# A change to a kernel

A Trainium2 kernel in Tile for eight cores. Each change is traced through the code before it is run; then its result is given, and at the end why.

## The inputs

From the reference program:

~~~python
kernel_name = 'mk_seq_postln_d2_jaxref_r8_027044'
~~~

The reference program's inputs, by name, type and shape, before any split over the cores:

~~~text
L0_attn_hidden_states: bfloat16 [8, 256, 128]
L0_attn_Wq: bfloat16 [256, 128]
L0_attn_Wk: bfloat16 [256, 128]
L0_attn_Wv: bfloat16 [1024, 128]
L0_attn_Wo: bfloat16 [128, 1024]
L0_attn_g_weight: bfloat16 [64]
L0_ffn_gate_w: bfloat16 [2, 128]
L0_ffn_w1: bfloat16 [2, 128, 512]
L0_ffn_b1: bfloat16 [2, 512]
L0_ffn_w2: bfloat16 [2, 512, 128]
L0_ffn_b2: bfloat16 [2, 128]
L0_ffn_sw1: bfloat16 [128, 512]
L0_ffn_sb1: bfloat16 [512]
L0_ffn_sw2: bfloat16 [512, 128]
L0_ffn_sb2: bfloat16 [128]
L1_attn_W_qkv: bfloat16 [128, 384]
L1_attn_W_o: bfloat16 [128, 128]
L1_ffn_Wg: bfloat16 [8, 128]
L1_ffn_W1: bfloat16 [8, 256, 128]
L1_ffn_W2: bfloat16 [8, 256, 128]
L1_ffn_W3: bfloat16 [8, 128, 256]
~~~

## The kernel

This version passes the check below.

~~~python
import numpy as np
from concourse.mybir import DependencyClass, DependencyInfo, DependencyReason
from concourse import mybir
import concourse.bass as bass
F32 = mybir.dt.float32
F16 = mybir.dt.float16
F32R = mybir.dt.float32r
BF16 = mybir.dt.bfloat16
AF = mybir.ActivationFunctionType
ALU = mybir.AluOpType
AX = mybir.AxisListType
EPS = 1e-5
FILL = 0.7
SC = float(1.0 / np.sqrt(8.0))
ALL8 = ("core_a", "core_b", "hbm")
class Op:
    __slots__ = ("eng", "dur", "calls", "outs", "ins", "preds", "succs", "prio", "idx", "lat")
ESZ = {F32: 4, F32R: 4, F16: 2, BF16: 2}
def _box(ap):
    ps_, pn = ap.ap[0]
    sz = ESZ[ap.dtype]
    p0, f0 = divmod(ap.offset, ps_) if ps_ else (0, ap.offset)
    ext = sum((n - 1) * st for st, n in ap.ap[1:])
    return ap.tensor.name, p0, p0 + pn, f0 * sz, (f0 + ext + 1) * sz
def _psum(ap):
    return ap.tensor.name.startswith("bank")
def _n(ap):
    return int(np.prod([n for _, n in ap.ap[1:]]))
class Recorder:
    LAT = {"PE": 200, "ACT": 170, "DVE": 170, "Pool": 170, "SP": 0}
    def __init__(self, tc, nc):
        self.tc, self.nc = tc, nc
        self.ops, self.open = [], None
        self.avail, self.dummy = {}, None
    def add(self, eng, dur, call, outs, ins, lat=None):
        if self.open is not None and eng == "PE":
            o = self.open
            if o.calls:
                o.dur += dur
                o.calls.append(call)
                o.outs += outs
                o.ins += ins
                return
        else:
            o = Op()
        o.eng, o.dur, o.calls, o.outs, o.ins = eng, dur, [call], list(outs), list(ins)
        o.lat = self.LAT[eng] if lat is None else lat
        o.idx = len(self.ops)
        self.ops.append(o)
    def group(self):
        rec = self
        class Group:
            def __enter__(self):
                rec.open = Op()
                rec.open.calls = []
            def __exit__(self, *a):
                rec.open = None
        return Group()
    def table(self, name):
        self.add("ACT", 1283, lambda: self.nc.scalar.preload_act_table_set(name), ["table"], [], 0)
    def send(self, k, dst, src, cc):
        def call():
            inc = cc.remote_dma_broadcast_einops(dst, src, remote_sem=cc.sems[k], repeat="R p f -> S p R f")
            cc.wait_inc(cc.sems[k], inc, acquire=[dst])
        self.add("Pool", 1000, call, [dst], [src], 5500 if k == 0 else 1000)
    def proxy(self, eng):
        rec = self
        real = {"PE": self.nc.tensor, "ACT": self.nc.scalar, "DVE": self.nc.vector, "Pool": self.nc.gpsimd,
                "SP": self.nc.sync}[eng]
        class Proxy:
            def __getattr__(self, name):
                f = getattr(real, name)
                def call(*a, **kw):
                    aps = [x for x in [*a, *kw.values()] if hasattr(x, "tensor") and hasattr(x, "ap")]
                    out, ins = aps[0], aps[1:]
                    rec.add(eng, rec.cost(eng, name, out, ins), lambda: f(*a, **kw),
                            [] if eng == "SP" else [out], ins + (["table"] if eng == "ACT" else []))
                return call
        return Proxy()
    def cost(self, eng, name, out, ins):
        ptr = sum(_n(x) == 1 and x.dtype == F32 for x in ins[1:])
        if eng == "PE":
            lhs, rhs = (ins[0], ins[1]) if name == "matmul" else (ins[1], ins[0])
            n = _n(rhs) if name == "matmul" else 128
            conc = 4 if lhs.ap[0][1] <= 32 or _n(lhs) <= 32 else 2 if _n(lhs) == 64 else 1
            return (n * 0.516 + (66 if lhs.dtype == F32R else 0)) / conc
        if eng == "ACT":
            return (51 if _psum(ins[0]) else 93) + 0.833 * _n(out) + 93 * ptr
        if eng == "DVE":
            if name == "memset":
                return 60 + 0.5 * _n(out)
            small = all(ESZ[x.dtype] == 2 for x in [out, *ins] if _n(x) > 1)
            ps = any(_psum(x) for x in ins)
            n = _n(ins[0]) if name in ("bn_stats", "max") else _n(out)
            f = 1.04
            if small:
                f = 0.52 if ps or name == "tensor_tensor" else 0.26
                if name == "scalar_tensor_tensor":
                    f = 1.04
            return 65 + f * n + 60 * ptr
        if eng == "Pool":
            if _n(out) == 1:
                return 500 if name == "tensor_tensor" else 175
            return 95 + (2.0 if name == "tensor_tensor" else 0.9) * _n(out)
        return 400
    def link(self):
        hist = {}
        for o in self.ops:
            preds = {}
            def need(p, data):
                if p is o:
                    return
                if p.eng == o.eng:
                    w = 0 if o.eng == "PE" or not data else 130
                else:
                    w = p.lat if data else 60
                preds[p] = max(preds.get(p, 0), w)
            touched = [(k, (ap, 0, 128, 0, 1 << 20) if isinstance(ap, str) else _box(ap))
                       for k, aps in (("r", o.ins), ("w", o.outs)) for ap in aps]
            for k, x in touched:
                bank = x[0].startswith("bank")
                for p, pk, y in hist.get(x[0], ()):
                    if k == "r" and pk == "r":
                        continue
                    hit = x[1] < y[2] and y[1] < x[2] and x[3] < y[4] and y[3] < x[4]
                    if hit or (bank and k == "w"):
                        need(p, pk == "w")
            for k, x in touched:
                hist.setdefault(x[0], []).append((o, k, x))
            o.preds, o.succs = preds, {}
        for o in self.ops:
            for p, w in o.preds.items():
                p.succs[o] = w
        for o in reversed(self.ops):
            o.prio = o.dur + max([w + s.prio for s, w in o.succs.items()], default=0)
    def start0(self, o):
        return max([self.avail.get(x.tensor.name, 0) for x in o.ins if not isinstance(x, str)] + [0])
    def schedule(self):
        self.link()
        free = {"PE": 800, "ACT": 1600, "DVE": 300, "Pool": 5400, "SP": 7000}
        ready = {o: self.start0(o) for o in self.ops}
        left = {o: len(o.preds) for o in self.ops}
        cand = [o for o in self.ops if not left[o]]
        order, when = [], {}
        while cand:
            est = {o: max(free[o.eng], ready[o]) for o in cand}
            first = min(cand, key=lambda o: (est[o], -o.prio))
            lim = est[first] + 60
            best = max((o for o in cand if o.eng == first.eng and est[o] <= lim), key=lambda o: (o.prio, -o.idx))
            cand.remove(best)
            t0 = est[best]
            order.append((t0, free[best.eng], best))
            when[best] = t0
            end = t0 + best.dur
            free[best.eng] = end
            for s, w in best.succs.items():
                ready[s] = max(ready[s], end + w)
                left[s] -= 1
                if not left[s]:
                    cand.append(s)
        assert len(order) == len(self.ops)
        self.span = max(free.values())
        print("SPAN", self.span, {e: sum(o.dur for o in self.ops if o.eng == e) for e in free})
        order.sort(key=lambda x: x[0])
        return order
    def emit(self):
        with self.tc.manual_schedule():
            for t0, was, o in self.schedule():
                if o.eng == "PE" and t0 - was > 200 and t0 > 1500:
                    for _ in range(int((t0 - was - 100) * FILL / 66)):
                        self.dummy()
                for c in o.calls:
                    c()
def input_shard_spec():
    return {
        "L0_attn_hidden_states": (ALL8, None, None),
        "L1_ffn_W1": (ALL8, None, None),
        "L1_ffn_W2": (ALL8, None, None),
        "L1_ffn_W3": (ALL8, None, None),
    }
def _consts():
    import ml_dtypes
    bf = ml_dtypes.bfloat16
    p = np.arange(128)[:, None]
    c = np.arange(128)[None, :]
    ident = (p == c)
    ind = np.zeros((128, 256), np.float32)
    ind[:64, 128] = 1.0 / 256
    ind[64:, 129] = 1.0 / 256
    pm = np.zeros((128, 2), np.float32)
    par = (np.arange(128) % 32) // 16
    pm[:, 0] = par == 0
    pm[:, 1] = par == 1
    cum = np.where(c >= p, 1.0, 0.0).astype(bf)
    ca = np.concatenate([ident.astype(bf), pm.view(bf), cum, np.ones((128, 128), bf)], 1)
    m01 = np.where(c >= p, 1.0, 0.0).astype(np.float16)
    ch = np.concatenate([ident.astype(np.float16), m01], 1)
    selb = np.zeros((128, 4, 128), np.float32)
    for g in range(3):
        for cc in range(4):
            selb[32 * g + cc, cc, :] = 1.0
    cb = np.concatenate([ind, np.ones((128, 128), np.float32), selb.reshape(128, -1)], 1).astype(bf)
    gsel = np.zeros((128, 4, 128), np.float16)
    for rg in range(4):
        gsel[rg * 2, rg, :64] = 0.5
        gsel[rg * 2 + 1, rg, 64:] = 0.5
    kmask = np.zeros((128, 4, 128), np.float16)
    for j in range(4):
        kmask[(np.arange(128) % 32) // 8 == j, j, :] = 1.0
    onez = np.zeros((128, 4, 32), np.float16)
    for j in range(4):
        onez[:, j, 8 * j:8 * j + 8] = 1.0
    cg = np.concatenate([gsel.reshape(128, -1), kmask.reshape(128, -1), onez.reshape(128, -1)], 1)
    i = np.arange(128) % 8
    theta = 1.0 / (10000.0 ** ((i % 4) / 4.0))
    ang = np.arange(256)[None, :] * theta[:, None]
    C = np.cos(ang)
    Sn = np.sin(ang) * np.where(i < 4, -1.0, 1.0)[:, None]
    cf = np.concatenate([ident, C, Sn], 1).astype(np.float32)
    return ca, ch, cb, cg, cf
def kernel(tc, ins, outs):
    from contextlib import ExitStack
    nc = tc.nc
    out = outs[0]
    ca, ch, cb, cg, cf = _consts()
    ca_d = nc.inline_tensor(ca, name="cst_a")
    ch_d = nc.inline_tensor(ch, name="cst_h")
    cb_d = nc.inline_tensor(cb, name="cst_b")
    cg_d = nc.inline_tensor(cg, name="cst_g")
    cf_d = nc.inline_tensor(cf, name="cst_f")
    I = {k: v[:] for k, v in ins.items()}
    with ExitStack() as es:
        sb = es.enter_context(tc.sbuf_pool(name="sb", bufs=1))
        ps = es.enter_context(tc.psum_pool(name="ps", bufs=1))
        bank = [ps.tile([128, 512], F32, name=f"bank{i}") for i in range(8)]
        turn = [0, 0]
        R = Recorder(tc, nc)
        V, ACT, G, T, SP = R.proxy("DVE"), R.proxy("ACT"), R.proxy("Pool"), R.proxy("PE"), R.proxy("SP")
        def S(shape, dt, name):
            return sb.tile(shape, dt, name=name)
        def PB(t, shape, dt=F32):
            b = bank[turn[0] % 3] if t == 0 else bank[3 + turn[1] % 4]
            turn[t] += 1
            n = int(np.prod(shape[1:]))
            ap = b[:] if dt == F32 else b[:].bitcast(dt)
            ap = ap[0:shape[0], 0:n]
            return ap.rearrange("p (a b) -> p a b", a=shape[1]) if len(shape) == 3 else ap
        mm = T.matmul
        def bc3(ap, k):
            return ap.unsqueeze(1).broadcast_to([ap.shape[0], k, ap.shape[-1]])
        nc.scalar.preload_act_table_set("natural_log_exp_and_others")
        CA = S([128, 388], BF16, "CA")
        CH = S([128, 256], F16, "CH")
        CB = S([128, 896], BF16, "CB")
        CG = S([128, 1152], F16, "CG")
        CF = S([128, 512], F32, "CF")
        CI = S([128, 128], F32, "CI")
        xb = S([128, 2, 128], BF16, "xb")
        wq = S([128, 2, 128], BF16, "wq")
        wk = S([128, 2, 128], BF16, "wk")
        wv = S([128, 8, 128], BF16, "wv")
        wo = S([128, 1024], BF16, "wo")
        w1n = S([128, 2, 128], BF16, "w1n")
        w2n = S([128, 2, 128], BF16, "w2n")
        w3n = S([128, 256], BF16, "w3n")
        wf1 = S([128, 3, 512], BF16, "wf1")
        wf2 = S([128, 3, 4, 128], BF16, "wf2")
        wqkv = S([128, 384], BF16, "wqkv")
        wo1 = S([128, 128], BF16, "wo1")
        wgn = S([8, 128], BF16, "wgn")
        gb = S([128, 64], BF16, "gb")
        gwb = S([128, 2], BF16, "gwb")
        brow = S([128, 128], BF16, "brow")
        b2r = S([128, 128], BF16, "b2r")
        nc.sync.dma_start(out=xb[:], in_=I["L0_attn_hidden_states"][0].rearrange("(t p) d -> p t d", p=128))
        nc.scalar.dma_start(out=CA[:], in_=ca_d[:, :])
        nc.sync.dma_start(out=wk[:], in_=I["L0_attn_Wk"].rearrange("(c p) d -> p c d", p=128))
        nc.scalar.dma_start(out=wq[:], in_=I["L0_attn_Wq"].rearrange("(c p) d -> p c d", p=128))
        nc.sync.dma_start(out=wv[:, 0:4], in_=I["L0_attn_Wv"].rearrange("(c p) d -> p c d", p=128)[:, 0:4])
        nc.scalar.dma_start(out=wv[:, 4:8], in_=I["L0_attn_Wv"].rearrange("(c p) d -> p c d", p=128)[:, 4:8])
        nc.sync.dma_start(out=CH[:], in_=ch_d[:, :])
        nc.sync.dma_start(out=CB[:], in_=cb_d[:, :])
        nc.sync.dma_start(out=CG[:], in_=cg_d[:, :])
        nc.sync.dma_start(out=CI[:], in_=cf_d[:, 0:128])
        nc.gpsimd.memset(brow[:], 0.0)
        nc.gpsimd.memset(b2r[:], 0.0)
        nc.gpsimd.dma_start(out=gb[:], in_=I["L0_attn_g_weight"].unsqueeze(0).broadcast_to([128, 64]))
        nc.sync.dma_start(out=wo[:], in_=I["L0_attn_Wo"][:, :])
        nc.gpsimd.dma_start(out=gwb[:], in_=I["L0_ffn_gate_w"].rearrange("e d -> d e"))
        nc.sync.dma_start(out=w1n[:], in_=I["L1_ffn_W1"][0].rearrange("(p c) d -> p c d", c=2))
        nc.sync.dma_start(out=w2n[:], in_=I["L1_ffn_W2"][0].rearrange("(p c) d -> p c d", c=2))
        nc.sync.dma_start(out=w3n[:], in_=I["L1_ffn_W3"][0])
        for e in range(2):
            nc.gpsimd.dma_start(out=brow[32 * e:32 * e + 4, :], in_=I["L0_ffn_b1"][e].rearrange("(c p) -> c p", c=4))
        nc.gpsimd.dma_start(out=brow[64:68, :], in_=I["L0_ffn_sb1"].rearrange("(c p) -> c p", c=4))
        nc.sync.dma_start(out=wf1[:, 2, :], in_=I["L0_ffn_sw1"][:, :])
        nc.sync.dma_start(out=wf1[:, 0:2, :], in_=I["L0_ffn_w1"].rearrange("e d h -> d e h"))
        nc.sync.dma_start(out=CF[:], in_=cf_d[:, 128:640])
        nc.gpsimd.dma_start(out=b2r[0:2, :], in_=I["L0_ffn_b2"][:, :])
        nc.gpsimd.dma_start(out=b2r[2:3, :], in_=I["L0_ffn_sb2"].unsqueeze(0))
        nc.sync.dma_start(out=wf2[:, 2], in_=I["L0_ffn_sw2"].rearrange("(c p) d -> p c d", c=4))
        for e in range(2):
            nc.sync.dma_start(out=wf2[:, e], in_=I["L0_ffn_w2"][e].rearrange("(c p) d -> p c d", c=4))
        nc.sync.dma_start(out=wqkv[:], in_=I["L1_attn_W_qkv"][:, :])
        nc.sync.dma_start(out=wo1[:], in_=I["L1_attn_W_o"][:, :])
        nc.sync.dma_start(out=wgn[:], in_=I["L1_ffn_Wg"][:, :])
        R.avail = {k[:].tensor.name: v for k, v in (
            (xb, 2800), (CA, 3200), (wk, 3600), (wq, 4050), (wv, 5700), (CH, 5800), (CB, 6600), (CG, 7400), (CI, 7800),
            (gb, 5000), (wo, 8600), (gwb, 6000), (w1n, 8800), (w2n, 9000), (w3n, 9200), (wf1, 10500), (brow, 7500),
            (b2r, 8000), (CF, 11400), (wf2, 13600), (wqkv, 13900), (wo1, 14100), (wgn, 14300))}
        idb = CA[:, 0:128]
        pm = CA[:, 128:132].bitcast(F32)
        id16 = CH[:, 0:128]
        m01 = CH[:, 128:256]
        cum = CA[:, 132:260]
        allone = CA[:, 260:388]
        indb = CB[:, 0:256]
        onesb = CB[:, 256:384]
        selb = CB[:, 384:896]
        gsel0 = CG[:, 0:512].rearrange("p (j m) -> p j m", j=4)
        kmask = CG[:, 512:1024].rearrange("p (j m) -> p j m", j=4)
        onez = CG[:, 1024:1152].rearrange("p (j m) -> p j m", j=4)
        id32 = CI[:].bitcast(F32R)
        rC = CF[:, 0:256].rearrange("p (t n) -> p t n", t=2)
        rS = CF[:, 256:512].rearrange("p (t n) -> p t n", t=2)
        mhalf = S([128, 1], F32, "mhalf")
        V.memset(mhalf[:], -0.5)
        epsc = S([128, 1], F32, "epsc")
        V.memset(epsc[:], EPS)
        vz = S([128, 2, 4, 160], F16, "vz")
        V.memset(vz[:], 0.0)
        warm = S([128, 256], BF16, "warm")
        V.memset(warm[:], 0.0)
        R.dummy = lambda: nc.tensor.matmul(bank[7][:, 0:128], warm[:, 0:128], warm[:, 128:256], start=True, stop=True)
        px = PB(0, [128, 8, 128], BF16)
        for t in range(2):
            T.transpose(px[:, t, :], xb[:, t, :], idb)
        pw = PB(1, [128, 8, 128], BF16)
        for c in range(2):
            T.transpose(pw[:, 2 + c, :], wk[:, c, :], idb)
        for c in range(2):
            T.transpose(pw[:, c, :], wq[:, c, :], idb)
        xT = S([128, 2, 128], BF16, "xT")
        V.tensor_copy(xT[:], px[:, 0:2, :])
        wqkT = S([128, 4, 128], BF16, "wqkT")
        V.tensor_copy(wqkT[:], pw[:, 0:4, :])
        xTf = xT[:].rearrange("p t n -> p (t n)")
        qT = S([128, 2, 256], F16, "qT")
        kEO = S([128, 2, 2, 256], F16, "kEO")
        pq = PB(0, [128, 2, 256])
        pk = PB(1, [128, 2, 256])
        for c in range(2):
            mm(pk[:, c, :], wqkT[:, 2 + c, :], xTf, start=True, stop=True)
        for c in range(2):
            mm(pq[:, c, :], wqkT[:, c, :], xTf, start=True, stop=True)
        ACT.copy(qT[:], pq[:])
        V.tensor_scalar(kEO[:, 0], pk[:], pm[:, 0:1], None, ALU.mult)
        V.tensor_scalar(kEO[:, 1], pk[:], pm[:, 1:2], None, ALU.mult)
        pv_ = PB(0, [128, 8, 128], BF16)
        for c in range(8):
            T.transpose(pv_[:, c, :], wv[:, c, :], idb)
        wvT = S([128, 8, 128], BF16, "wvT")
        V.tensor_copy(wvT[:], pv_[:])
        pc = PB(1, [128, 2, 128])
        mm(pc[:, 0, :], xb[:, 0, :], cum, start=True, stop=True)
        mm(pc[:, 1, :], xb[:, 0, :], allone, start=True, stop=False)
        mm(pc[:, 1, :], xb[:, 1, :], cum, start=False, stop=True)
        xc = S([128, 2, 128], F32R, "xc")
        wvTr = S([128, 8, 128], F32R, "wvTr")
        G.tensor_copy(wvTr[:], wvT[:])
        v0 = S([128, 2, 1024], F16, "v0")
        A = {}
        def l0_v(kt):
            for hh in range(2):
                pp = PB(1, [128, 512])
                mm(pp[:], xT[:, kt, :], wvT[:].rearrange("p c e -> p (c e)")[:, hh * 512:(hh + 1) * 512],
                   start=True, stop=True)
                V.tensor_copy(v0[:, kt, hh * 512:(hh + 1) * 512], pp[:])
        gsel = S([128, 4, 2, 64], F32R, "gsel")
        woT = S([128, 8, 128], F32R, "woT")
        G.tensor_tensor(gsel[:].rearrange("p j a e -> p (j a) e"),
                                    gsel0.rearrange("p j (a e) -> p (j a) e", a=2),
                                    bc3(gb[:], 8), ALU.mult)
        wall = S([128, 8, 768], BF16, "wall")
        every = [S([128, 8, 128], BF16, f"every{t}") for t in range(2)]
        wloc = S([128, 768], BF16, "wloc")
        cc = es.enter_context(tc.collective(replica_groups=[list(range(8))],
                                            shared_outs=[wall[:], every[0][:], every[1][:]], sems=3))
        def prep_wo():
            pw = PB(0, [128, 8, 128], BF16)
            for c in range(8):
                T.transpose(pw[:, c, :], wo[:, c * 128:(c + 1) * 128], idb)
            ACT.copy(woT[:], pw[:])
        def prep_experts():
            pw = PB(0, [128, 6, 128], BF16)
            for c in range(2):
                T.transpose(pw[:, c, :], w1n[:, c, :], idb)
                T.transpose(pw[:, 2 + c, :], w2n[:, c, :], idb)
                T.transpose(pw[:, 4 + c, :], w3n[:].rearrange("p (f c) -> p c f", c=2)[:, c, :], idb)
            V.tensor_copy(wloc[:], pw[:].rearrange("p c f -> p (c f)"))
            R.send(0, wall[:], wloc[:], cc)
        gwm = S([128, 2], F16, "gwm")
        wsw = S([128, 256], BF16, "wsw")
        wgT = S([128, 8], F32, "wgT")
        def prep_small():
            G.tensor_scalar(gwm[:, 0:1], gwb[:, 0:1], -1.0, None, ALU.mult)
            G.tensor_copy(gwm[:, 1:2], gwb[:, 1:2])
            for a in range(2):
                G.tensor_copy(
                    wsw[:].rearrange("p (h a i) -> p a h i", a=2, i=4)[:, a],
                    wqkv[:, 0:256].rearrange("p (h a i) -> p a h i", a=2, i=4)[:, 1 - a])
        wo1r = S([128, 128], F32R, "wo1r")
        def prep_wg():
            G.tensor_copy(wo1r[:], wo1[:])
            pgw = PB(0, [128, 8], BF16)
            T.transpose(pgw[:], wgn[:], idb[0:8, 0:8])
            V.tensor_copy(wgT[:], pgw[:])
        w1T = [wall[:, e, 0:512].rearrange("p (w c f) -> p w c f", w=2, c=2) for e in range(8)]
        w3T = [wall[:, e, 512:768].rearrange("p (c f) -> p c f", c=2) for e in range(8)]
        def ln_stats(ps, nm, pool_rsqrt=False):
            st = S([128, 6], F32, f"st{nm}")
            mv = S([128, 2], F32, f"mv{nm}")
            rs = S([128, 1], F32, f"rs{nm}")
            V.bn_stats(st[:], ps)
            V.bn_aggr(mv[:], st[:])
            if pool_rsqrt:
                ve = S([128, 1], F32, f"ve{nm}")
                G.tensor_scalar(ve[:], mv[:, 1:2], EPS, None, ALU.add)
                G.tensor_tensor(rs[:], ve[:], mhalf[:], ALU.pow)
            else:
                ln_ = S([128, 1], F32, f"ln{nm}")
                ACT.activation(ln_[:], mv[:, 1:2], AF.Ln, bias=epsc[:])
                ACT.activation(rs[:], ln_[:], AF.Exp, scale=-0.5)
            return mv, rs
        def ln_mid(ps, t, nm):
            mv, rs = ln_stats(ps, nm)
            x32 = S([128, 128], F32R, f"x32_{nm}")
            V.tensor_scalar(x32[:], ps, mv[:, 0:1], rs[:], ALU.subtract, ALU.mult)
            pt = PB(t, [128, 128])
            mm(pt[:], x32[:], id32, start=True, stop=True)
            xTt = S([128, 128], F16, f"xT_{nm}")
            ACT.copy(xTt[:], pt[:])
            return x32, xTt
        qkr, k4s = {}, {}
        Y = {}
        outt = [S([128, 128], BF16, f"outt{t}") for t in range(2)]
        last_exp = {}
        table = []
        def silu_table():
            if not table:
                table.append(1)
                R.table("silu_and_others")
        def prog(t):
            for kb in range(t, -1, -1):
                for rgs in ((0, 1), (2, 3)) if t == 0 else ((0, 1, 2, 3),):
                    ps = {rg: PB(t, [128, 4, 128]) for rg in rgs}
                    with R.group():
                        for s in (0, 2, 1, 3):
                            c, par = s // 2, s % 2
                            for rg in rgs:
                                r = slice(32 * rg, 32 * rg + 32)
                                mm(ps[rg][:, s, :], kEO[r, par, c, kb * 128:(kb + 1) * 128],
                                   qT[r, c, t * 128:(t + 1) * 128], start=True, stop=True)
                    for rg in rgs:
                        a = S([128, 4, 128], F16, f"A{t}{kb}{rg}")
                        ACT.activation(a[:], ps[rg][:], AF.Square, bias=1.0, scale=0.25)
                        if kb == t:
                            V.tensor_tensor(a[:], a[:], bc3(m01, 4), ALU.mult)
                        A[t, kb, rg] = a
                yield
            yn = S([128, 8, 128], F32R, f"yn{t}")
            def yt_(c):
                yt = PB(t, [128, 4, 128])
                with R.group():
                    for rg in range(4):
                        mm(yt[:, rg, :], wvTr[:, c * 4 + rg, :], xc[:, t, :], start=(rg == 0), stop=False,
                           skip_group_check=True)
                return yt
            yts = [yt_(c) for c in range(2)] if t == 1 else []
            for c in range(2):
                yt = yts[c] if t == 1 else yt_(c)
                with R.group():
                    for rg in range(4):
                        for kt in range(t, -1, -1):
                            for par in range(2):
                                h = c * 8 + rg * 2 + par
                                mm(yt[64 * par:64 * par + 64, rg, :], v0[:, kt, h * 64:(h + 1) * 64],
                                   A[t, kt, rg][:, c * 2 + par, :],
                                   start=False, stop=(kt == 0), skip_group_check=True)
                y2 = S([128, 4, 128], BF16, f"y2{t}{c}")
                ACT.activation(y2[:], yt[:], AF.Square)
                pm_ = PB(t, [128, 128])
                with R.group():
                    for rg in range(4):
                        mm(pm_[:], indb[:, 128 - 2 * rg:256 - 2 * rg], y2[:, rg, :], start=(rg == 0), stop=(rg == 3))
                rms = S([128, 128], F32R, f"rms{t}{c}")
                lnm = S([128, 128], F32, f"lnm{t}{c}")
                ACT.activation(lnm[:], pm_[:], AF.Ln, bias=epsc[:])
                ACT.activation(rms[:], lnm[:], AF.Exp, scale=-0.5)
                ys = S([128, 4, 128], F32, f"ys{t}{c}")
                ACT.copy(ys[:], yt[:])
                pbc = PB(t, [128, 4, 128])
                with R.group():
                    for rg in range(4):
                        mm(pbc[:, rg, :], gsel[:, rg].rearrange("p a e -> p (a e)"), rms[:], start=True, stop=True)
                V.tensor_tensor(yn[:, c * 4:(c + 1) * 4, :], ys[:], pbc[:], ALU.mult)
                yield
            po = PB(t, [128, 128])
            mm(po[:], idb, xb[:, t, :], start=True, stop=False)
            for c in range(2):
                with R.group():
                    for k in range(4 * c, 4 * c + 4):
                        mm(po[:], yn[:, k, :], woT[:, k, :], start=False, stop=(k == 7))
            x32, xTt = ln_mid(po[:], t, f"0{t}")
            yield
            def ph_(g):
                p = PB(t, [128, 512])
                mm(p[:], brow[32 * g:32 * g + 32, :], selb[32 * g:32 * g + 32, :], start=True, stop=False,
                   skip_group_check=True)
                return p
            phs = {2: ph_(2)}
            pg = PB(t, [128, 128])
            with R.group():
                for e in range(2):
                    mm(pg[:], gwm[:, e:e + 1].broadcast_to([128, 128]), xTt[:], start=(e == 0), stop=(e == 1))
            phs[0] = ph_(0)
            xm = S([128, 2, 128], F16, f"xm{t}")
            V.scalar_tensor_tensor(xm[:, 0, :], pg[:], 0.0, xTt[:], ALU.is_le, ALU.mult)
            V.scalar_tensor_tensor(xm[:, 1, :], pg[:], 0.0, xTt[:], ALU.is_gt, ALU.mult)
            hbs = {}
            for g in (2, 0, 1):
                rhs = xTt[:] if g == 2 else xm[:, g, :]
                if g == 0:
                    phs[1] = ph_(1)
                with R.group():
                    for c in range(4):
                        mm(phs[g][:, c * 128:(c + 1) * 128], wf1[:, g, c * 128:(c + 1) * 128], rhs, start=False,
                           stop=(c == 3), skip_group_check=True)
                hb = S([128, 4, 128], F16, f"hb{t}{g}")
                if g == 0:
                    V.tensor_scalar(hb[:].rearrange("p c n -> p (c n)"), phs[g][:], 0.0, None, ALU.max)
                else:
                    ACT.activation(hb[:].rearrange("p c n -> p (c n)"), phs[g][:], AF.Relu)
                hbs[g] = hb
            po = PB(t, [128, 128])
            mm(po[:], onesb, b2r[:], start=True, stop=False)
            mm(po[:], id32, x32[:], start=False, stop=False)
            for g in (2, 0, 1):
                with R.group():
                    for c in range(4):
                        mm(po[:], hbs[g][:, c, :], wf2[:, g, c, :], start=False, stop=(g == 1 and c == 3))
            yield
            x32, xTt = ln_mid(po[:], t, f"1{t}")
            Y[t] = x32
            yield
            pp = PB(t, [128, 4, 128])
            with R.group():
                mm(pp[:, 0, :], wqkv[:, 0:128], xTt[:], start=True, stop=True)
                mm(pp[:, 1, :], wqkv[:, 128:256], xTt[:], start=True, stop=True)
                mm(pp[:, 2, :], wsw[:, 0:128], xTt[:], start=True, stop=True)
                mm(pp[:, 3, :], wsw[:, 128:256], xTt[:], start=True, stop=True)
            r1 = S([128, 2, 128], F32, f"r1{t}")
            r2 = S([128, 2, 128], F32, f"r2{t}")
            qk = S([128, 2, 128], F16, f"qk{t}")
            V.tensor_tensor(r1[:], pp[:, 0:2, :], bc3(rC[:, t, :], 2), ALU.mult)
            V.tensor_tensor(r2[:], pp[:, 2:4, :], bc3(rS[:, t, :], 2), ALU.mult)
            V.tensor_tensor(qk[:], r1[:], r2[:], ALU.add)
            k4 = S([128, 4, 128], F16, f"k4{t}")
            V.tensor_tensor(k4[:], kmask, bc3(qk[:, 1, :], 4), ALU.mult)
            qkr[t], k4s[t] = qk, k4
            pvv = PB(t, [128, 128])
            mm(pvv[:], xTt[:], wqkv[:, 256:384], start=True, stop=True)
            ACT.copy(vz[:, t].rearrange("p r (j w) -> p r j w", w=40)[:, :, :, 0:8],
                           pvv[:].rearrange("p (r j i) -> p r j i", r=4, j=4))
            yield "kv"
            P = {}
            for kb in range(t, -1, -1):
                for rgs in ((0, 1), (2, 3)) if t == 0 else ((0, 1, 2, 3),):
                    ps = {rg: PB(t, [128, 4, 128]) for rg in rgs}
                    with R.group():
                        for j in range(4):
                            for rg in rgs:
                                r = slice(32 * rg, 32 * rg + 32)
                                mm(ps[rg][:, j, :], k4s[kb][r, j, :], qk[r, 0, :], start=True, stop=True)
                    for rg in rgs:
                        p_ = S([128, 4, 128], F16, f"P{t}{kb}{rg}")
                        ACT.activation(p_[:], ps[rg][:], AF.Exp, scale=SC)
                        if kb == t:
                            V.tensor_tensor(p_[:], p_[:], bc3(m01, 4), ALU.mult)
                        P[kb, rg] = p_
                yield
            pO = PB(t, [128, 128])
            pD = PB(t, [128, 128])
            for kb in range(t, -1, -1):
                with R.group():
                    for j in range(4):
                        for rg in range(4):
                            o = slice(32 * rg, 32 * rg + 32)
                            mm(pD[o, :], onez[:, j, :], P[kb, rg][:, j, :], start=(kb == t and j == 0),
                               stop=(kb == 0 and j == 3), skip_group_check=True)
                        for rg in range(4):
                            o = slice(32 * rg, 32 * rg + 32)
                            mm(pO[o, :], vz[:, kb, rg, 32 * j:32 * j + 32], P[kb, rg][:, j, :],
                               start=(kb == t and j == 0), stop=(kb == 0 and j == 3), skip_group_check=True)
            lD = S([128, 128], F32, f"lD{t}")
            rD = S([128, 128], F32, f"rD{t}")
            ACT.activation(lD[:], pD[:], AF.Ln)
            ACT.activation(rD[:], lD[:], AF.Exp, scale=-1.0)
            oT = S([128, 128], F32R, f"oT{t}")
            V.tensor_tensor(oT[:], pO[:], rD[:], ALU.mult)
            pf = PB(t, [128, 128])
            mm(pf[:], id32, Y[t][:], start=True, stop=False)
            mm(pf[:], oT[:], wo1r[:], start=False, stop=True)
            yield
            mv, rs = ln_stats(pf[:], f"2{t}", pool_rsqrt=(t == 1))
            x32 = S([128, 128], F32R, f"x32_2{t}")
            V.tensor_scalar(x32[:], pf[:], mv[:, 0:1], rs[:], ALU.subtract, ALU.mult)
            pt = PB(t, [128, 128])
            mm(pt[:], x32[:], id32, start=True, stop=True)
            xT16 = S([128, 128], F16, f"xT16{t}")
            xT32 = S([128, 128], F32, f"xT32{t}")
            V.tensor_copy(xT32[:], pt[:])
            V.tensor_copy(xT16[:], pt[:])
            yield "ffn1"
            pg = PB(t, [128, 8])
            mm(pg[:], xT32[:], wgT[:], start=True, stop=True)
            p1 = {}
            def h1(q):
                p1[q] = PB(t, [128, 4, 128])
                with R.group():
                    for k in range(4):
                        e, c = 2 * q + k // 2, k % 2
                        mm(p1[q][:, k, :], w1sel(0, e, c), xT16[:], start=True, stop=True)
            def w1sel(w, e, c):
                return wall[:, e, (w * 2 + c) * 128:(w * 2 + c + 1) * 128]
            s1 = {}
            def silu(q):
                s1[q] = S([128, 4, 128], F16, f"s1{t}{q}")
                silu_table()
                ACT.activation(s1[q][:], p1[q][:], AF.Silu)
            h1(0)
            sc = S([128, 8], F32, f"sc{t}")
            V.tensor_copy(sc[:], pg[:])
            mx = S([128, 8], F32, f"mx{t}")
            V.max(mx[:], sc[:])
            nb = S([128, 1], F32, f"nb{t}")
            V.tensor_scalar(nb[:], mx[:, 0:1], mx[:, 1:2], -0.5, ALU.add, ALU.mult)
            th = S([128, 8], F32, f"th{t}")
            silu_table()
            ACT.activation(th[:], sc[:], AF.Tanh, bias=nb[:])
            silu(0)
            mk = S([128, 8], F32, f"mk{t}")
            V.tensor_scalar(mk[:], sc[:], mx[:, 1:2], 0.5, ALU.is_ge, ALU.mult)
            gt = S([128, 8], F16, f"gt{t}")
            V.scalar_tensor_tensor(gt[:], th[:], 1.0, mk[:], ALU.add, ALU.mult)
            h1(1)
            silu(1)
            xg = S([128, 8, 128], F16, f"xg{t}")
            for hf in range(2):
                pgb = PB(t, [128, 4, 128])
                with R.group():
                    for k in range(4):
                        e = hf * 4 + k
                        mm(pgb[:, k, :], gt[:, e:e + 1].broadcast_to([128, 128]), id16, start=True, stop=True)
                gsrc = pgb
                if hf == 1:
                    gsrc = S([128, 4, 128], F16, f"g16{t}{hf}")
                    ACT.copy(gsrc[:], pgb[:])
                V.tensor_tensor(xg[:, hf * 4:hf * 4 + 4, :], gsrc[:], bc3(xT16[:], 4), ALU.mult)
            yield
            hd, p2 = {}, {}
            def h2(q):
                p2[q] = PB(t, [128, 4, 128])
                with R.group():
                    for k in range(4):
                        e, c = 2 * q + k // 2, k % 2
                        mm(p2[q][:, k, :], w1sel(1, e, c), xg[:, e, :], start=True, stop=True)
                hd[q] = S([128, 4, 128], BF16, f"hd{t}{q}")
                V.tensor_tensor(hd[q][:], p2[q][:], s1[q][:], ALU.mult)
            def w3(q):
                with R.group():
                    for k in range(4):
                        e, c = 2 * q + k // 2, k % 2
                        mm(acc[:], hd[q][:, k, :], wall[:, e, 512 + c * 128:512 + c * 128 + 128], start=False,
                           stop=(q == 3 and k == 3))
            h2(0)
            h1(2)
            silu(2)
            yield
            h2(1)
            h1(3)
            silu(3)
            acc = PB(t, [128, 128])
            mm(acc[:], id32, x32[:], start=True, stop=False)
            w3(0)
            yield
            h2(2)
            w3(1)
            yield
            h2(3)
            w3(2)
            w3(3)
            if t == 1:
                R.table("natural_log_exp_and_others")
            mv, rs = ln_stats(acc[:], f"3{t}", pool_rsqrt=(t == 0))
            V.tensor_scalar(outt[t][:], acc[:], mv[:, 0:1], rs[:], ALU.subtract, ALU.mult)
            yield "done"
        gens = [prog(0), prog(1)]
        labels = [set(), set()]
        def step(t):
            try:
                labels[t].add(next(gens[t]))
                return True
            except StopIteration:
                return False
        step(0)
        V.tensor_copy(xc[:], pc[:])
        l0_v(0)
        step(1)
        step(0)
        l0_v(1)
        step(1)
        prep_wo()
        step(0)
        step(1)
        step(0)
        step(1)
        prep_experts()
        prep_small()
        step(1)
        prep_wg()
        while "kv" not in labels[0]:
            step(0)
            step(1)
        while "ffn1" not in labels[0] or "ffn1" not in labels[1]:
            if "ffn1" not in labels[0]:
                step(0)
            if "ffn1" not in labels[1]:
                step(1)
        live = [True, True]
        while any(live):
            for t in range(2):
                if live[t]:
                    live[t] = step(t)
        for t in range(2):
            R.send(1 + t, every[t][:], outt[t][:], cc)
            SP.dma_start(out=out.rearrange("b (t p) d -> p t b d", p=128)[:, t], in_=every[t][:])
        R.emit()
~~~

## The check

Each version is built for the chip and then run in the instruction-level simulator with its race detector on. The run must end, and the outputs must be finite and agree with the reference within bounds. A version can fail by a data race, a semaphore race, a deadlock, NaN or inf, wrong values, a read of memory that it has not written, or a refusal by the build. The simulator fills memory that was never written with NaN and refuses most reads of bytes that still belong to an earlier tile. Tile gives a tile its slot at its first write; tiles of one tag take their slots in the order in which the code first writes them, while other ready work may be reordered; a deadlock over slots is found when the kernel is built. The race detector takes semaphore waits and drains, with what follows from them, as order. Queue order serves between TensorE's matmuls and transposes, except in the row-tile case below; on another engine it does not order a compute instruction's write after an earlier compute instruction's read, whatever the distance. It also counts as data races, when nothing orders them, two engines on one PSUM bank and 32-partition quadrant, reads included; two matmuls from different row tiles of one tiling mode into one bank and quadrant; and two Pool instructions in which different Q7 cores both read or both write the same 16 partitions, the cores being counted from each operand's start partition. A wait on an engine's compute instruction covers its earlier compute instructions. Most reads of SBUF or PSUM bytes last written under another tensor's name are refused, padding included.

## Change 1, to the kernel above

~~~diff
--- before.py
+++ after.py
@@ -11,11 +11,12 @@
 AX = mybir.AxisListType
 EPS = 1e-5
 FILL = 0.7
+LN_LO, LN_HI = -6.9, 11.0
 SC = float(1.0 / np.sqrt(8.0))
 ALL8 = ("core_a", "core_b", "hbm")
 class Op:
     __slots__ = ("eng", "dur", "calls", "outs", "ins", "preds", "succs", "prio", "idx", "lat")
-ESZ = {F32: 4, F32R: 4, F16: 2, BF16: 2}
+ESZ = {F32: 4, F32R: 4, F16: 2, BF16: 2, mybir.dt.int32: 4}
 def _box(ap):
     ps_, pn = ap.ap[0]
     sz = ESZ[ap.dtype]
@@ -217,17 +218,19 @@
     C = np.cos(ang)
     Sn = np.sin(ang) * np.where(i < 4, -1.0, 1.0)[:, None]
     cf = np.concatenate([ident, C, Sn], 1).astype(np.float32)
-    return ca, ch, cb, cg, cf
+    bm = np.where(c <= p, 3e38, -3e38).astype(np.float32)
+    return ca, ch, cb, cg, cf, bm
 def kernel(tc, ins, outs):
-    from contextlib import ExitStack
+    from contextlib import ExitStack, nullcontext
     nc = tc.nc
     out = outs[0]
-    ca, ch, cb, cg, cf = _consts()
+    ca, ch, cb, cg, cf, bm = _consts()
     ca_d = nc.inline_tensor(ca, name="cst_a")
     ch_d = nc.inline_tensor(ch, name="cst_h")
     cb_d = nc.inline_tensor(cb, name="cst_b")
     cg_d = nc.inline_tensor(cg, name="cst_g")
     cf_d = nc.inline_tensor(cf, name="cst_f")
+    bm_d = nc.inline_tensor(bm, name="cst_m")
     I = {k: v[:] for k, v in ins.items()}
     with ExitStack() as es:
         sb = es.enter_context(tc.sbuf_pool(name="sb", bufs=1))
@@ -236,8 +239,9 @@
         turn = [0, 0]
         R = Recorder(tc, nc)
         V, ACT, G, T, SP = R.proxy("DVE"), R.proxy("ACT"), R.proxy("Pool"), R.proxy("PE"), R.proxy("SP")
+        sfx = ""
         def S(shape, dt, name):
-            return sb.tile(shape, dt, name=name)
+            return sb.tile(shape, dt, name=name + sfx)
         def PB(t, shape, dt=F32):
             b = bank[turn[0] % 3] if t == 0 else bank[3 + turn[1] % 4]
             turn[t] += 1
@@ -246,6 +250,7 @@
             ap = ap[0:shape[0], 0:n]
             return ap.rearrange("p (a b) -> p a b", a=shape[1]) if len(shape) == 3 else ap
         mm = T.matmul
+        group, table = R.group, R.table
         def bc3(ap, k):
             return ap.unsqueeze(1).broadcast_to([ap.shape[0], k, ap.shape[-1]])
         nc.scalar.preload_act_table_set("natural_log_exp_and_others")
@@ -304,6 +309,8 @@
         nc.sync.dma_start(out=wqkv[:], in_=I["L1_attn_W_qkv"][:, :])
         nc.sync.dma_start(out=wo1[:], in_=I["L1_attn_W_o"][:, :])
         nc.sync.dma_start(out=wgn[:], in_=I["L1_ffn_Wg"][:, :])
+        BM = S([128, 128], F32, "BM")
+        nc.sync.dma_start(out=BM[:], in_=bm_d[:, :])
         R.avail = {k[:].tensor.name: v for k, v in (
             (xb, 2800), (CA, 3200), (wk, 3600), (wq, 4050), (wv, 5700), (CH, 5800), (CB, 6600), (CG, 7400), (CI, 7800),
             (gb, 5000), (wo, 8600), (gwb, 6000), (w1n, 8800), (w2n, 9000), (w3n, 9200), (wf1, 10500), (brow, 7500),
@@ -445,16 +452,16 @@
         Y = {}
         outt = [S([128, 128], BF16, f"outt{t}") for t in range(2)]
         last_exp = {}
-        table = []
+        switched = []
         def silu_table():
-            if not table:
-                table.append(1)
-                R.table("silu_and_others")
+            if not switched:
+                switched.append(1)
+                table("silu_and_others")
         def prog(t):
             for kb in range(t, -1, -1):
                 for rgs in ((0, 1), (2, 3)) if t == 0 else ((0, 1, 2, 3),):
                     ps = {rg: PB(t, [128, 4, 128]) for rg in rgs}
-                    with R.group():
+                    with group():
                         for s in (0, 2, 1, 3):
                             c, par = s // 2, s % 2
                             for rg in rgs:
@@ -471,7 +478,7 @@
             yn = S([128, 8, 128], F32R, f"yn{t}")
             def yt_(c):
                 yt = PB(t, [128, 4, 128])
-                with R.group():
+                with group():
                     for rg in range(4):
                         mm(yt[:, rg, :], wvTr[:, c * 4 + rg, :], xc[:, t, :], start=(rg == 0), stop=False,
                            skip_group_check=True)
@@ -479,7 +486,7 @@
             yts = [yt_(c) for c in range(2)] if t == 1 else []
             for c in range(2):
                 yt = yts[c] if t == 1 else yt_(c)
-                with R.group():
+                with group():
                     for rg in range(4):
                         for kt in range(t, -1, -1):
                             for par in range(2):
@@ -490,7 +497,7 @@
                 y2 = S([128, 4, 128], BF16, f"y2{t}{c}")
                 ACT.activation(y2[:], yt[:], AF.Square)
                 pm_ = PB(t, [128, 128])
-                with R.group():
+                with group():
                     for rg in range(4):
                         mm(pm_[:], indb[:, 128 - 2 * rg:256 - 2 * rg], y2[:, rg, :], start=(rg == 0), stop=(rg == 3))
                 rms = S([128, 128], F32R, f"rms{t}{c}")
@@ -500,7 +507,7 @@
                 ys = S([128, 4, 128], F32, f"ys{t}{c}")
                 ACT.copy(ys[:], yt[:])
                 pbc = PB(t, [128, 4, 128])
-                with R.group():
+                with group():
                     for rg in range(4):
                         mm(pbc[:, rg, :], gsel[:, rg].rearrange("p a e -> p (a e)"), rms[:], start=True, stop=True)
                 V.tensor_tensor(yn[:, c * 4:(c + 1) * 4, :], ys[:], pbc[:], ALU.mult)
@@ -508,7 +515,7 @@
             po = PB(t, [128, 128])
             mm(po[:], idb, xb[:, t, :], start=True, stop=False)
             for c in range(2):
-                with R.group():
+                with group():
                     for k in range(4 * c, 4 * c + 4):
                         mm(po[:], yn[:, k, :], woT[:, k, :], start=False, stop=(k == 7))
             x32, xTt = ln_mid(po[:], t, f"0{t}")
@@ -520,7 +527,7 @@
                 return p
             phs = {2: ph_(2)}
             pg = PB(t, [128, 128])
-            with R.group():
+            with group():
                 for e in range(2):
                     mm(pg[:], gwm[:, e:e + 1].broadcast_to([128, 128]), xTt[:], start=(e == 0), stop=(e == 1))
             phs[0] = ph_(0)
@@ -532,7 +539,7 @@
                 rhs = xTt[:] if g == 2 else xm[:, g, :]
                 if g == 0:
                     phs[1] = ph_(1)
-                with R.group():
+                with group():
                     for c in range(4):
                         mm(phs[g][:, c * 128:(c + 1) * 128], wf1[:, g, c * 128:(c + 1) * 128], rhs, start=False,
                            stop=(c == 3), skip_group_check=True)
@@ -546,7 +553,7 @@
             mm(po[:], onesb, b2r[:], start=True, stop=False)
             mm(po[:], id32, x32[:], start=False, stop=False)
             for g in (2, 0, 1):
-                with R.group():
+                with group():
                     for c in range(4):
                         mm(po[:], hbs[g][:, c, :], wf2[:, g, c, :], start=False, stop=(g == 1 and c == 3))
             yield
@@ -554,7 +561,7 @@
             Y[t] = x32
             yield
             pp = PB(t, [128, 4, 128])
-            with R.group():
+            with group():
                 mm(pp[:, 0, :], wqkv[:, 0:128], xTt[:], start=True, stop=True)
                 mm(pp[:, 1, :], wqkv[:, 128:256], xTt[:], start=True, stop=True)
                 mm(pp[:, 2, :], wsw[:, 0:128], xTt[:], start=True, stop=True)
@@ -577,7 +584,7 @@
             for kb in range(t, -1, -1):
                 for rgs in ((0, 1), (2, 3)) if t == 0 else ((0, 1, 2, 3),):
                     ps = {rg: PB(t, [128, 4, 128]) for rg in rgs}
-                    with R.group():
+                    with group():
                         for j in range(4):
                             for rg in rgs:
                                 r = slice(32 * rg, 32 * rg + 32)
@@ -589,10 +596,19 @@
                             V.tensor_tensor(p_[:], p_[:], bc3(m01, 4), ALU.mult)
                         P[kb, rg] = p_
                 yield
+            yield from tail(t, P)
+        bad = S([128, 2, 128], BF16, "bad")
+        def check(t, lD):
+            if sfx:
+                return
+            cl = S([128, 128], F32, f"cl{t}")
+            G.tensor_scalar(cl[:], lD[:], LN_LO, LN_HI, ALU.max, ALU.min)
+            G.tensor_tensor(bad[:, t, :], cl[:], lD[:], ALU.not_equal)
+        def tail(t, P):
             pO = PB(t, [128, 128])
             pD = PB(t, [128, 128])
             for kb in range(t, -1, -1):
-                with R.group():
+                with group():
                     for j in range(4):
                         for rg in range(4):
                             o = slice(32 * rg, 32 * rg + 32)
@@ -606,6 +622,7 @@
             rD = S([128, 128], F32, f"rD{t}")
             ACT.activation(lD[:], pD[:], AF.Ln)
             ACT.activation(rD[:], lD[:], AF.Exp, scale=-1.0)
+            check(t, lD)
             oT = S([128, 128], F32R, f"oT{t}")
             V.tensor_tensor(oT[:], pO[:], rD[:], ALU.mult)
             pf = PB(t, [128, 128])
@@ -627,7 +644,7 @@
             p1 = {}
             def h1(q):
                 p1[q] = PB(t, [128, 4, 128])
-                with R.group():
+                with group():
                     for k in range(4):
                         e, c = 2 * q + k // 2, k % 2
                         mm(p1[q][:, k, :], w1sel(0, e, c), xT16[:], start=True, stop=True)
@@ -658,7 +675,7 @@
             xg = S([128, 8, 128], F16, f"xg{t}")
             for hf in range(2):
                 pgb = PB(t, [128, 4, 128])
-                with R.group():
+                with group():
                     for k in range(4):
                         e = hf * 4 + k
                         mm(pgb[:, k, :], gt[:, e:e + 1].broadcast_to([128, 128]), id16, start=True, stop=True)
@@ -671,14 +688,14 @@
             hd, p2 = {}, {}
             def h2(q):
                 p2[q] = PB(t, [128, 4, 128])
-                with R.group():
+                with group():
                     for k in range(4):
                         e, c = 2 * q + k // 2, k % 2
                         mm(p2[q][:, k, :], w1sel(1, e, c), xg[:, e, :], start=True, stop=True)
                 hd[q] = S([128, 4, 128], BF16, f"hd{t}{q}")
                 V.tensor_tensor(hd[q][:], p2[q][:], s1[q][:], ALU.mult)
             def w3(q):
-                with R.group():
+                with group():
                     for k in range(4):
                         e, c = 2 * q + k // 2, k % 2
                         mm(acc[:], hd[q][:, k, :], wall[:, e, 512 + c * 128:512 + c * 128 + 128], start=False,
@@ -701,7 +718,7 @@
             w3(2)
             w3(3)
             if t == 1:
-                R.table("natural_log_exp_and_others")
+                table("natural_log_exp_and_others")
             mv, rs = ln_stats(acc[:], f"3{t}", pool_rsqrt=(t == 0))
             V.tensor_scalar(outt[t][:], acc[:], mv[:, 0:1], rs[:], ALU.subtract, ALU.mult)
             yield "done"
@@ -742,7 +759,51 @@
             for t in range(2):
                 if live[t]:
                     live[t] = step(t)
+        onesr = onesb[:, 0:1]
+        pf_ = PB(1, [1, 256])
+        mm(pf_, onesr, bad[:].rearrange("p t n -> p (t n)"), start=True, stop=True)
+        flag = S([1, 1], F32, "flag")
+        V.tensor_reduce(flag[:], pf_, AX.X, ALU.add)
+        flagi = S([1, 1], mybir.dt.int32, "flagi")
+        V.tensor_copy(flagi[:], flag[:])
+        R.emit()
+        V, ACT, G, T = nc.vector, nc.scalar, nc.gpsimd, nc.tensor
+        mm, group, table, sfx = T.matmul, nullcontext, (lambda name: None), "f"
+        def max_probs(t):
+            P = {}
+            for rg in range(4):
+                r = slice(32 * rg, 32 * rg + 32)
+                s32 = S([128, 4, t + 1, 128], F32, f"s32{t}{rg}")
+                for kb in range(t + 1):
+                    p_ = PB(t, [128, 4, 128])
+                    for j in range(4):
+                        mm(p_[:, j, :], qkr[t][r, 0, :], k4s[kb][r, j, :], start=True, stop=True)
+                    if kb == t:
+                        V.tensor_tensor(s32[:, :, kb, :], p_, bc3(BM[:], 4), ALU.min)
+                    else:
+                        V.tensor_copy(s32[:, :, kb, :], p_)
+                nm = S([128, 4], F32, f"nm{t}{rg}")
+                V.tensor_reduce(nm[:], s32[:].rearrange("p j k m -> p j (k m)"), AX.X, ALU.max)
+                V.tensor_scalar(nm[:], nm[:], -SC, None, ALU.mult)
+                pn = S([128, 4, t + 1, 128], F16, f"pn{t}{rg}")
+                for j in range(4):
+                    ACT.activation(pn[:, j], s32[:, j], AF.Exp, bias=nm[:, j:j + 1], scale=SC)
+                for kb in range(t + 1):
+                    pt = PB(t, [128, 4, 128], F16)
+                    for j in range(4):
+                        T.transpose(pt[:, j, :], pn[:, j, kb, :], id16)
+                    P[kb, rg] = S([128, 4, 128], F16, f"P{t}{kb}{rg}")
+                    V.tensor_copy(P[kb, rg][:], pt)
+            return P
+        n_bad = nc.values_load(flagi[0:1, 0:1], engines=[mybir.EngineType.PE, mybir.EngineType.Activation,
+                                                         mybir.EngineType.DVE, mybir.EngineType.Pool],
+                               min_val=0, max_val=1 << 16)
+        with tc.If(n_bad > 0, preferred_fallthrough_block=False):
+            for t in range(2):
+                for _ in tail(t, max_probs(t)):
+                    pass
         for t in range(2):
-            R.send(1 + t, every[t][:], outt[t][:], cc)
-            SP.dma_start(out=out.rearrange("b (t p) d -> p t b d", p=128)[:, t], in_=every[t][:])
-        R.emit()
+            inc = cc.remote_dma_broadcast_einops(every[t][:], outt[t][:], remote_sem=cc.sems[1 + t],
+                                                 repeat="R p f -> S p R f")
+            cc.wait_inc(cc.sems[1 + t], inc, acquire=[every[t][:]])
+            nc.sync.dma_start(out=out.rearrange("b (t p) d -> p t b d", p=128)[:, t], in_=every[t][:])
~~~

### Trace

1. Hunks in order.
 - Constants: `LN_LO, LN_HI` are added, and `ESZ` gains int32.
 - `_consts` returns a sixth array `bm`, [128,128] float32. `bm_d` is an inline tensor, `BM` an SBUF tile filled by a sync DMA.
 - `S` now builds `name=name + sfx`. `group` and `table` become rebindable names, and the list `table` becomes `switched`.
 - Every `R.group()` in `prog` becomes `group()`.
 - `prog` is cut after the `P` loop: `yield from tail(t, P)`. `bad` and `check` are added, with two Pool instructions per token tile.
 - After the generators: a matmul into `pf_`, a reduce, an int copy, `R.emit()`, rebinding to the plain engines, `max_probs`, `values_load`, a `tc.If` block, and the two sends traced directly instead of through the recorder.

2. Does the split of `prog` lose a name? `tail` uses `Y[t]`, `vz`, `onez`, `wo1r`, `wall`, `id32` and `outt`, all from `kernel`. `x32`, `xT16`, `xT32`, `acc`, `p1` and `s1` are assigned inside `tail` before their use; `acc = PB(t, [128, 128])` precedes `w3(0)`. The labels "kv" and "ffn1" still reach `step`, the first from `prog` and the second through `yield from`. The split closes.

3. Does rebinding reach the nested functions? `V, ACT, G, T = nc.vector, ...` and `mm, group, table, sfx = ...` are assignments in `kernel`'s own scope, so the closures see the new values. Calls recorded earlier hold their bound `f` in a lambda. `send` uses its argument `cc`. Nothing recorded changes meaning.

4. Are the new recorded operands legal and written? `check` reads `lD`, written by `ACT.activation(lD[:], pD[:], AF.Ln)`. Both Pool instructions work on SBUF tiles, so the rule that GpSimd cannot touch PSUM is kept. `cl` is written on Pool and read by the next Pool instruction at the same partitions, so each Q7 core reads what it wrote itself. `bad[:, 0, :]` and `bad[:, 1, :]` cover all 256 columns before `mm(pf_, onesr, bad...)`, and `link` records both as predecessors by name and box. `onesr` is column 256 of `CB`, which is 1.0. `pf_` is [1,256] float32, 1024 bytes, inside one bank. `start=True, stop=True` overwrites, and the reduce reads partition 0 only, the partition written. The sum is float32, at most 32768, so the int copy is exact.

5. Does `cost` or `_box` break on them? `flagi` has `ESZ` 4 through the added entry. In `cost` for the copy, `small` is `all()` over nothing and gives True, with no lookup failing. `tensor_reduce` takes the branch `n = _n(out)` = 1. This closes.

6. Do the sends still follow the writers of `outt`? The recorded `V.tensor_scalar(outt[t][:], ...)` is emitted by `R.emit()` before the broadcast is traced, and the possible rewrite in the `If` also comes first. Tile derives the waits from tile accesses. `cc.sems[1 + t]` and `wait_inc` keep their one increment each.

7. Does the new code fit? Each `S` call has a unique name and the pool is `bufs=1`, so each name holds its own slot. The suffix "f" makes every fallback tile a new name, even where the scheduled tile of that name is dead. The growth is large, so bytes per partition are added.
 - Constants `CA` to `CI`: 776 + 512 + 1792 + 2304 + 2048 + 512 = 7944.
 - Loaded tiles `xb` to `b2r`: 15236. Running total 23180.
 - `mhalf` to `outt`, among them `wall` 12288, `every` 4096, `woT`, `wvTr` and `v0` 4096 each, `vz` 2560: 44588. Running total 67768.
 - `prog` for both t: `A` 12288, `yn` 8192, `y2` 4096, `rms` and `lnm` 4096, `ys` 8192, `x32` and `xT` of two norms 3072, `xm` 1024, `hb` 6144, `r1`, `r2`, `qk` and `k4` 7168, `P` 12288: 66560. Running total 134328.
 - `tail` per t: `lD`, `rD`, `oT`, `x32_2`, `xT32` 512 each, `xT16` 256, `s1` 4096, `xg` 2048, `g16` 1024, `hd` 4096: 14080, so 28160 for both. Running total 162488, plus a few hundred bytes of statistics.

8. The passing code thus stands near 159 KiB, inside the about 208 KiB (212992 bytes) that the Trainium skill's page on SBUF leaves per partition on trn2. Now the additions.
 - `BM` 512, `bad` 512, `cl` 2 × 512: 2048. Total 164536.
 - `tail` again with "f": 28160. Total 192696.
 - `s32` at t = 0: 4·1·128·4 = 2048, four times, 8192; at t = 1: 4096, four times, 16384. Total 217272, already above 212992.
 - `pn`: 4 × 1024 + 4 × 2048 = 12288. Total 229560.
 - Fallback `P`: 4 + 8 tiles of 1024 = 12288. Total 241848.

 The sum is about 236 KiB, some 28 KiB over the usable space and above even the 224 KiB of the same SBUF page, before any padding.

9. Could the fallback tiles take the slots of dead ones? Sharing goes by tag, and here every tag differs: `f"s32{t}{rg}"` with "f" matches no earlier tile, nor does `P...f`. The only SBUF pool is `sb`, opened once for the kernel by `es.enter_context(tc.sbuf_pool(name="sb", bufs=1))`, and it closes at the end. Whether `sbuf_pool` reclaims bytes across tags is not shown; by the tag rule it does not. The question is whether the `If` escapes the count. It does not, because its body is traced and allocated whatever `n_bad` is at run time.

10. Remaining places, briefly. `values_load` names PE, Activation, DVE and Pool; the `If` body issues on those four only, with no DMA. In `max_probs` each bank holds matmuls of a single row group between evacuations, and Tile orders the rotation by its reads. `T.transpose` writes float16 into a float16 view, and four 128-column runs start on 4-byte boundaries. `bm` gives 3e38 for c <= p and −3e38 otherwise, so `ALU.min` masks future keys in the [query, key] layout; `s32` stays finite and each row has its diagonal. The argument order of `tensor_reduce(flag[:], pf_, AX.X, ALU.add)` cannot be confirmed from the printed lines.

11. If space were available, the main path would compute the same values as before, with `n_bad` 0 unless a log-sum leaves [−6.9, 11]. No race or hang emerges in the recorded part. The space total stands first: it is met at build on every schedule, and only cross-tag reuse inside the pool would avert it. Forecast: the build refuses the kernel for lack of SBUF space.

Verdict before the run: the build refuses it (chance of passing: 30 in 100).

### Result

The version was refused by the build.

~~~text
AssertionError: tensor_tensor on nc.gpsimd: not_equal with in0 dt.float32, in1 dt.float32 and out dt.bfloat16 has no Pool-engine datapath: with a floating-point out the Pool engine runs only pow, or add, subtract and mult on floating-point inputs (neuron-cc: NCC_IBIR766 "the Pool engine only supports pow/add/subtract/mult for float TensorTensor", or NCC_IXCG966 / NCC_IXCG083 when in0 is a 32- or 64-bit integer); use nc.vector.tensor_tensor
~~~

## Trying a fix

The message refuses a Pool `tensor_tensor` whose operation is `not_equal`, with float32 inputs and a bfloat16 output. Change 1 adds that call in `check`: `G.tensor_tensor(bad[:, t, :], cl[:], lD[:], ALU.not_equal)`. `G` records it for `nc.gpsimd`, and `R.emit()` builds it. The preceding `G.tensor_scalar` is not refused. The comparison needs VectorE. A Pool `subtract` would be legal, but signed differences could cancel in the later sum. The other printed Pool `tensor_tensor` calls use `mult` or `pow`. The refusal comes before the fallback is traced, so it also hides the total of step 8, 241848 bytes against 212992. Fallback `tail` (28160) and `P` (12288) repeat shapes of dead tiles. One tag for both versions removes 40448 bytes and leaves 201400 plus small statistics.

~~~diff
--- before.py
+++ after.py
@@ -242,5 +242,5 @@
         sfx = ""
         def S(shape, dt, name):
-            return sb.tile(shape, dt, name=name + sfx)
+            return sb.tile(shape, dt, name=name + sfx, tag=name)
         def PB(t, shape, dt=F32):
             b = bank[turn[0] % 3] if t == 0 else bank[3 + turn[1] % 4]
@@ -604,5 +604,5 @@
             cl = S([128, 128], F32, f"cl{t}")
             G.tensor_scalar(cl[:], lD[:], LN_LO, LN_HI, ALU.max, ALU.min)
-            G.tensor_tensor(bad[:, t, :], cl[:], lD[:], ALU.not_equal)
+            V.tensor_tensor(bad[:, t, :], cl[:], lD[:], ALU.not_equal)
         def tail(t, P):
             pO = PB(t, [128, 128])
~~~

VectorE compares the same float32 tiles and writes the same flags; Tile orders it after the Pool clamp. The shared tags leave about 197 KiB, below 208 KiB, while the fallback tiles keep separate names. Their predecessors are dead and have equal shapes, so reuse should only add waits. Remaining risks are slot release across the conditional, the argument order of `tensor_reduce`, and faults in the fallback that the early refusal hid. Chance of passing: 60 in 100.

The patched version passed the check.

The run confirms that `not_equal` builds on VectorE and that the kernel passes with shared tags; the patched version was not run on a chip. The patch cures the fault and keeps the flag. It gives up the comparison's place on Pool, and the fallback tiles that share a tag with a scheduled tile now wait for its slot. The try's "The comparison needs VectorE" says more than the message shows: it refuses a Pool `tensor_tensor` of this operation with a floating-point output and names VectorE as the remedy, and no other form on Pool was tried. The tag line was not tested alone, so a refusal for space without it is unproven. The run does not show that the `If` arm executed.

## Why change 1 failed

The build's message supplies the deciding rule: an ALU operation legal on one engine need not exist on another, and Pool's `tensor_tensor` with a floating-point output has no comparison. Before the change, the recorded Pool calls of that kind used only `mult` and `pow`, while the comparisons ran on VectorE. Neither the data nor the schedule decides the refusal.

On a chip. The build refuses this version, so no program exists and nothing reaches a chip.

The trace in hindsight. The build's refusal was forecast, but from a wrong cause: steps 7 to 9 rested on SBUF space.

Step 4 was the place to find the fault. It asked "Are the new recorded operands legal and written?" and tested memory, cores and coverage, but not the op against the engine and the dtypes.

Step 11 is false in "The space total stands first": the fallback tiles are requested only after `R.emit()`, where the recorded call is built. Its opening, "If space were available, the main path would compute the same values as before", is false too, since the build would still refuse.

The byte sums of steps 7 and 8 recount correctly, so lack of space is a likely second fault, but no run showed it. The patched version shared the tags in the same try that moved the comparison.

Step 10's doubt about the `tensor_reduce` argument order is settled: the patched version builds with it.

To carry over. When a change adds a `tensor_tensor` on the Pool engine, check the ALU op together with the input and output dtypes against what that engine can run, not only memory and partitions. With a floating-point output it runs only `pow`, or add, subtract and mult on floating-point inputs, so a `tensor_tensor` comparison such as `not_equal` with such an output goes to the Vector engine.
